# A change to a kernel

A Trainium2 kernel in raw Bass. Each change is traced through the code before it is run; then its result is given, and at the end why.

## The inputs

The reference program's inputs, by name, type and shape:

~~~text
L0_attn_out: float32 [16, 512, 128]
L0_attn_W_write: float32 [128, 128]
L0_attn_W_read: float32 [128, 128]
L0_attn_decay: float32 [2]
L0_attn_log_alpha: float32 [2]
L0_ffn_router_w: float32 [8, 128]
L0_ffn_w1: float32 [8, 256, 128]
L0_ffn_b1: float32 [8, 256]
L0_ffn_w2: float32 [8, 128, 256]
L0_ffn_b2: float32 [8, 128]
L0_c: float32 [16, 128]
L0_wmod: float32 [128, 768]
~~~

## The kernel

This version passes the check below. Parts that the changes do not touch are left out, as marked.

~~~python
from contextlib import ExitStack
import concourse.bass as bass
from concourse import mybir
F32 = mybir.dt.float32
F32R = mybir.dt.float32r
U32 = mybir.dt.uint32
ALU = mybir.AluOpType
ACT = mybir.ActivationFunctionType
P = 128
EPS = 1e-5
GATE_FLOOR = 0.25
E_CONST = 2.718281828459045
SA, CA, GA, SB, CB, GB = range(6)
HALVES = 2
class Batch:
    def __init__(self, pair, k=0):
        self.n = pair * 2 + k
        self.par = k % 2
        self.half = pair + k // 2
    def next(self):
        later = Batch(0, 0)
        later.n, later.par, later.half = self.n + 1, 1 - self.par, self.half + self.par
        return later
def wait(engine, semaphore, value):
    if isinstance(value, int) and value <= 0:
        return
    engine.wait_ge(semaphore, value)
def stand_alone(engine, passed):
    engine.sem_inc(passed, 1)
def adaln_retention_moe(nc, x, w_write, w_read, decay, log_alpha, router_w, w1, b1, w2, b2, c, wmod, out):
    B, T, D = x.shape
    H = decay.shape[0]
    DH = D // H
    E, F = b1.shape
    NC = T // P
    NM = 6
    NG = 3
    EH = E * HALVES
    assert D == P and F == HALVES * P and T == 512 and H == 2 and EH == 16 and B % 2 == 0
    LAST = (B - 4) // 2
    PIECES = 4
    EP = E // PIECES
    gates_dram = nc.dram_tensor("gate_rows_dram", [NG, B, P], F32, kind="Internal").ap()
    combine_dram = nc.dram_tensor("combine_rows", [2, NC, E, P], F32, kind="Internal").ap()
    with ExitStack() as ctx:
        def sb(name, shape, dt=F32):
            return ctx.enter_context(nc.sbuf_tensor(name, shape, dt))
        def psum(name, shape):
            return ctx.enter_context(nc.psum_tensor(name, shape, F32))
        def sem(name):
            return ctx.enter_context(nc.semaphore(name))
# ... lines 52 to 85 left out
        wwt = sb("wwt", [P, P])
        wrt = sb("wrt", [P, P])
        wrt_g = sb("wrt_g", [P, P])
        rwt = sb("rwt", [P, E])
        b1t = sb("b1t", [P, EH])
        b2t = sb("b2t", [P, E])
        w1_raw = sb("w1_raw", [P, EH, P])
        w2_raw = sb("w2_raw", [P, E, F])
        w1_hi = sb("w1_hi", [P, EH, P], F32R)
        w1_lo = sb("w1_lo", [P, EH, P], F32R)
        w2_hi = sb("w2_hi", [P, EH, P], F32R)
        w2_lo = sb("w2_lo", [P, EH, P], F32R)
        cur = sb("cur", [P, 2, NM])
        gate_rows = sb("gate_rows", [P, 2, NG, P])
        x_in = sb("x_in", [P, 2, T])
        stats = sb("stats", [P, 2, NC, 6])
        moments = sb("moments", [P, 2, NC, 2])
        var_eps = sb("var_eps", [P, 2, NC])
        rstd = sb("rstd", [P, 2, NC])
        minus_mean = sb("minus_mean", [P, 2, NC])
        xhat = sb("xhat", [P, 2, T])
        h_t = sb("h_t", [P, T + 1])
        h_tok = sb("h_tok", [P, T])
        x_base = sb("x_base", [P, T])
        v_sb = sb("v_sb", [P, T])
        kept = sb("kept", [P, H, T])
        wk_g = sb("wk_g", [P, 3 * P])
        rk_g = sb("rk_g", [P, 3 * P])
        state = sb("state", [P, 3, P])
        r_t = sb("r_t", [P, T])
        x1 = sb("x1", [P, 2, T])
# ... lines 117 to 120 left out
        top_val = sb("top_val", [P, NC, 8])
        top_idx = sb("top_idx", [P, NC, 8], U32)
        top_f = sb("top_f", [P, NC, 2])
        gap = sb("gap", [P, NC])
# ... lines 125 to 136 left out
        f_t = sb("f_t", [P, T])
        out_sb = sb("out_sb", [P, 2, T])
        ps_mid = [psum(f"ps_mid{i}", [P, T]) for i in range(2)]
        ps_y = [psum(f"ps_y{i}", [P, T]) for i in range(2)]
# ... lines 141 to 144 left out
        N_SMALL = 5
        N_DECAY = 1 + 2 * H
# ... lines 147 to 151 left out
        w2_loaded = sem("w2_loaded")
        x_loaded = [sem(f"x_loaded{i}") for i in range(2)]
        s_pool = sem("pool_const")
        exp_c_ready = sem("exp_c_ready")
        exp_decay_ready = sem("exp_decay_ready")
        log_gamma_ready = sem("log_gamma_ready")
        mask_powers = sem("mask_powers")
        powers_ready = sem("powers_ready")
        silu_ready = sem("silu_ready")
        silu_copied = sem("silu_copied")
        gamma_ready = sem("gamma_ready")
        lag_clipped = sem("lag_clipped")
        small_ready = sem("small_weights_ready")
        s_dve0 = sem("dve_setup_steps")
        s_turn = sem("small_weights_turned")
        s_mask = sem("masks_ready")
        gate_cols_ready = sem("gate_cols_ready")
        gate_rows_turned = sem("gate_rows_turned")
        gate_rows_copied = sem("gate_rows_copied")
        gate_rows_stored = sem("gate_rows_stored")
        rows_loaded = [sem(f"gate_rows_loaded{i}") for i in range(2)]
        x_rows = x.rearrange("b (c p) d -> b p c d", p=P)
        out_rows = out.rearrange("b (c p) d -> b p c d", p=P)
        def chunks(ap):
            return ap.rearrange("p (c d) -> p c d", d=P)
        combine_loaded = [[sem(f"combine_loaded{i}_{j}") for j in range(PIECES)] for i in range(2)]
        out_stored = [sem(f"out_stored{i}") for i in range(2)]
        combine_stored = sem("combine_stored")
        xhat_turned = sem("xhat_turned")
        scores_ready = sem("scores_ready")
        values_ready = sem("values_ready")
        updates_ready = sem("updates_ready")
        reads_ready = sem("reads_ready")
        mixed_ready = sem("mixed_ready")
        xhat2_turned = sem("xhat2_turned")
        logits_ready = sem("logits_ready")
        combine_turned = sem("combine_turned")
        ffn_turned = sem("ffn_turned")
# ... lines 190 to 208 left out
        states_ready = sem("states_ready")
        x1_ready = sem("x1_ready")
        h2_lo_ready = sem("h2_lo_ready")
        logits_copied = sem("logits_copied")
# ... lines 213 to 220 left out
        f_scaled = sem("f_scaled")
        out_ready = sem("out_ready")
        eps_added = [sem(f"eps_added{i}") for i in range(2)]
        rstd_ready = [sem(f"rstd_ready{i}") for i in range(2)]
        normalized = [sem(f"normalized{i}") for i in range(2)]
        pool_passed = sem("pool_passed")
        rk_scaled = sem("rk_scaled")
        h_tok_step = sem("h_tok_step")
        base_step = sem("base_step")
        wrt_gated = sem("wrt_gated")
        gap_exp_ready = sem("gap_exp_ready")
        y_added = sem("y_added")
        ROUTER_STEPS = 7
        START = 12
        PREPARE = ({}, {0: (0, 1), 1: (2, 3), 6: (4, 5), 7: (6, 7)})
        BUSY_FIRST = 8
        BUSY = ({13: 6, 15: 3}, {0: 3, 1: 3, 2: 5, 8: 13, 9: 5, 11: 4})
        def first(a):
            return isinstance(a.n, int) and a.n == 0
        def blocks_of(q):
            hi, lo = (w1_hi, w1_lo) if q < 4 else (w2_hi, w2_lo)
            es = slice(4 * (q % 4), 4 * (q % 4) + 4)
            return (ps_mid + ps_y)[q % 4], hi[:, es, :], lo[:, es, :]
        def last_one(a):
            return isinstance(a.n, int) and a.n == B - 1
        def last_two(a):
            return isinstance(a.n, int) and a.n >= B - 2
        def do_parts(k, side, *groups):
            for a, table in groups:
                if a is not None:
                    for part in table.get((k, side), ()):
                        part(a)
        def run_slots(engine, slot):
            slot(None, None, Batch(0, 0), None, PREPARE[0], BUSY[0])
            slot(None, Batch(0, 0), Batch(0, 1), None, PREPARE[1], BUSY[1])
            slot(Batch(0, 0), Batch(0, 1), Batch(0, 2), None)
            for k in (1, 2):
                slot(Batch(0, k), Batch(0, k + 1), Batch(0, k + 2), Batch(0, k - 1))
            with engine.Fori(1, LAST, 1) as pair:
                for k in (1, 2):
                    slot(Batch(pair, k), Batch(pair, k + 1), Batch(pair, k + 2), Batch(pair, k - 1))
            slot(Batch(LAST, 1), Batch(LAST, 2), Batch(LAST, 3), Batch(LAST, 0))
            slot(Batch(LAST, 2), Batch(LAST, 3), None, Batch(LAST, 1))
            slot(Batch(LAST, 3), None, None, Batch(LAST, 2))
            slot(None, None, None, Batch(LAST, 3))
        with nc.Block() as block:
            @block.sync
            def _(sp):
                sp.dma_start(c_sb[:], c).then_inc(s_c, 16)
                sp.dma_start(chunks(x_in[:, 0, :]), x_rows[0]).then_inc(x_loaded[0], 16)
                sp.dma_start(wmod_sb[:], wmod).then_inc(s_wmod, 16)
                sp.dma_start(decay_all[:], decay.partition_broadcast(P)).then_inc(s_decay, 16)
                for h in range(H):
                    rows = slice(h * DH, (h + 1) * DH)
                    sp.dma_start(decay_row[rows, :], decay[h:h + 1].partition_broadcast(DH)).then_inc(s_decay, 16)
                    sp.dma_start(alpha_row[rows, :], log_alpha[h:h + 1].partition_broadcast(DH)).then_inc(s_decay, 16)
                for dst, src in ((ww_sb, w_write), (wr_sb, w_read), (rw_sb, router_w), (b2_sb, b2)):
                    sp.dma_start(dst[:], src).then_inc(s_small, 16)
                sp.dma_start(b1_sb[:], b1.rearrange("e (a f) -> (e a) f", a=HALVES)).then_inc(s_small, 16)
                sp.dma_start(chunks(x_in[:, 1, :]), x_rows[1]).then_inc(x_loaded[1], 16)
                for q in range(4):
                    es = slice(4 * q, 4 * q + 4)
                    sp.dma_start(w1_raw[:, es, :],
                                 w1.rearrange("e (a f) h -> f (e a) h", a=HALVES)[:, es, :]).then_inc(w1_loaded, 16)
                def hold(semaphore, value):
                    wait(sp, semaphore, value)
                    stand_alone(sp, sp_passed)
                def load_gate_rows(a):
                    sp.dma_start(gate_rows[:, a.par, :, :],
                                 gates_dram[:, a.n, :].partition_broadcast(P)).then_inc(rows_loaded[a.par], 16)
                def load_x(a):
                    hold(x1_ready, a.n - 1)
                    load_gate_rows(a)
                    sp.dma_start(chunks(x_in[:, a.par, :]), x_rows[a.n]).then_inc(x_loaded[a.par], 16)
                def store(f):
                    hold(out_ready, f.n + 1)
                    sp.dma_start(out_rows[f.n], chunks(out_sb[:, f.par, :])).then_inc(out_stored[f.par], 16)
                def spread_combine(a):
                    hold(combine_copied, a.n + 1)
                    for j in range(PIECES):
                        hold(combine_loaded[a.par][j], 16 * a.half)
                    sp.dma_start(combine_dram[a.par].rearrange("c e t -> (c e) t"),
                                 combine_t[:]).then_inc(combine_stored, 16)
                    hold(combine_stored, 16 * (a.n + 1))
                    hold(y_weighted, E * (a.n - 1))
                    for j in range(PIECES):
                        es = slice(j * EP, (j + 1) * EP)
                        sp.dma_start(combine_all[:, a.par, :, es, :],
                                     combine_dram[a.par, :, es, :].partition_broadcast(P)).then_inc(
                                         combine_loaded[a.par][j], 16)
                def slot(b, late, early, f, prepare={}, busy={}):
                    if f is not None:
                        store(f)
                    if late is not None and early is not None and not last_one(early):
                        load_x(early.next())
                    if late is not None:
                        spread_combine(late)
                hold(gate_rows_copied, 1)
                sp.dma_start(gates_dram.rearrange("j b d -> (j b) d"), gate_rows_all[:]).then_inc(gate_rows_stored, 16)
                hold(gate_rows_stored, 16)
                for k in range(2):
                    load_gate_rows(Batch(0, k))
                for q in range(4):
                    es = slice(2 * q, 2 * q + 2)
                    sp.dma_start(w2_raw[:, es, :], w2.rearrange("e h f -> h e f")[:, es, :]).then_inc(w2_loaded, 16)
                run_slots(sp, slot)
                for i in range(2):
                    sp.wait_ge(out_stored[i], 16 * (B // 2))
            @block.tensor
            def _(pe):
                mm, turn = nc.tensor.matmul, nc.tensor.transpose
                def w1_block(m, k):
                    if k == 0:
                        if first(m):
                            pe.wait_ge(weights_lo, 8)
                        pe.wait_ge(h2_hi_ready, m.n + 1)
                        pe.wait_ge(h2_lo_ready, m.n + 1)
                    wait(pe, g_hi_ready, EH * m.n + k - 1)
                    dst = ps_mid[k % 2][:]
                    mm(dst, w1_hi[:, k, :], h2_hi[:, m.par, :], start=True, stop=False)
                    mm(dst, w1_hi[:, k, :], h2_lo[:, m.par, :], start=False, stop=False)
                    mm(dst, w1_lo[:, k, :], h2_hi[:, m.par, :], start=False, stop=True).then_inc(mid_ready, 1)
                def w2_block(b, k):
                    e = k // 2
                    if k % 2 == 0:
                        wait(pe, y_weighted, E * b.n + e - 1)
                    pe.wait_ge(g_lo_ready, EH * b.n + k + 1)
                    dst = ps_y[e % 2][:]
                    mm(dst, w2_hi[:, k, :], g_hi[:, k % 4, :], start=(k % 2 == 0), stop=False)
                    mm(dst, w2_hi[:, k, :], g_lo[:, k % 4, :], start=False, stop=False)
                    mm(dst, w2_lo[:, k, :], g_hi[:, k % 4, :], start=False, stop=(k % 2 == 1)).then_inc(y_parts, 1)
                def keep_busy(n, bank=ps_y[1]):
                    for _ in range(n):
                        mm(bank[:, 0:P], ident[:], ident[:], start=True, stop=True)
                def turn_four(dst, src, done):
                    for i in range(NC):
                        last = turn(dst[:, i * P:(i + 1) * P], src[:, i * P:(i + 1) * P], ident[:])
                    last.then_inc(done, 1)
                def turn_small_weights():
                    pe.wait_ge(s_small, 16 * N_SMALL)
                    turn(bank2[:, 0:P], ww_sb[:], ident[:])
                    turn(bank2[:, P:2 * P], wr_sb[:], ident[:])
                    turn(bank2[:, 256:256 + E], rw_sb[:], ident[0:E, 0:E])
                    turn(bank2[:, 272:272 + EH], b1_sb[:], ident[0:EH, 0:EH])
                    turn(bank2[:, 288:288 + E], b2_sb[:], ident[0:E, 0:E]).then_inc(s_turn, 1)
                def turn_gates():
                    pe.wait_ge(gate_cols_ready, 1)
                    turn(bank3[0:NG * B, P:2 * P], gate_cols[:].rearrange("p j b -> p (j b)"),
                         ident[:]).then_inc(gate_rows_turned, 1)
                def turn_xhat(a):
                    pe.wait_ge(normalized[0], a.n + 1)
                    wait(pe, x1_ready, a.n)
                    turn_four(bank0, xhat[:, 0, :], xhat_turned)
                    if first(a):
                        turn_small_weights()
                        turn_gates()
                def turn_ffn(f):
                    pe.wait_ge(f_scaled, f.n + 1)
                    if not last_two(f):
                        pe.wait_ge(values_copied, f.n + 3)
                    else:
                        pe.wait_ge(logits_copied, B)
                    turn_four(bank1, f_t, ffn_turned)
                def scores(a):
                    pe.wait_ge(h_ready, a.n + 1)
                    if first(a):
                        pe.wait_ge(gate_rows_copied, 1)
                        pe.wait_ge(small_ready, 1)
# ... lines 389 to 396 left out
                def values(a):
                    wait(pe, logits_copied, a.n)
                    for i in range(NC):
                        last = mm(bank1[:, i * P:(i + 1) * P], h_t[:, i * P + 1:(i + 1) * P + 1], wwt[:],
                                  start=True, stop=True)
                    last.then_inc(values_ready, 1)
                def updates(a):
                    pe.wait_ge(wk_scaled, a.n + 1)
                    pe.wait_ge(values_copied, a.n + 1)
                    pe.wait_ge(scores_masked, a.n + 1)
                    for i in range(NC - 1):
                        last = mm(bank2[:, i * P:(i + 1) * P], wk_g[:, i * P:(i + 1) * P], v_sb[:, i * P:(i + 1) * P],
                                  start=True, stop=True)
                    last.then_inc(updates_ready, 1)
# ... lines 411 to 422 left out
                def mix(a):
                    pe.wait_ge(reads_copied, a.n + 1)
                    pe.wait_ge(wrt_gated, a.n + 1)
                    for i in range(NC):
                        cols = slice(i * P, (i + 1) * P)
                        last = mm(bank0[:, cols], r_t[:, cols], wrt_g[:], start=True, stop=True)
                    last.then_inc(mixed_ready, 1)
                def turn_xhat2(a):
                    pe.wait_ge(normalized[1], a.n + 1)
                    turn_four(bank2, xhat[:, 1, :], xhat2_turned)
                def router(a):
                    pe.wait_ge(h2_ready, a.n + 1)
                    wait(pe, out_ready, a.n - 1)
                    for i in range(NC):
                        last = mm(bank1[:, i * E:(i + 1) * E], h2[:, i * P:(i + 1) * P], rwt[:], start=True, stop=True)
                    last.then_inc(logits_ready, 1)
                def turn_combine(a):
                    pe.wait_ge(combine_ready, a.n + 1)
                    if not last_one(a):
                        pe.wait_ge(scores_masked, a.n + 2)
                    turn(bank3[0:NC * E, 0:P], combine[:].rearrange("p c e -> p (c e)"),
                         ident[:]).then_inc(combine_turned, 1)
                def turn_weights(q):
                    bank, _, _ = blocks_of(q)
                    pe.wait_ge(w1_loaded if q < 4 else w2_loaded, 64)
                    wait(pe, weights_lo, q - 3)
                    for j in range(4):
                        eh = 4 * (q % 4) + j
                        src = w1_raw[:, eh, :] if q < 4 else w2_raw[:, eh // 2, (eh % 2) * P:(eh % 2 + 1) * P]
                        last = turn(bank[:, j * P:(j + 1) * P], src, ident[:])
                    last.then_inc(weights_turned, 1)
# ... lines 454 to 456 left out
                ffn_parts = {(2, 2): (turn_ffn,)}
                def slot(b, late, early, f, prepare={}, busy={}):
                    for k in range(EH):
                        def parts(side):
                            do_parts(k, side, (f, ffn_parts), (late, late_parts), (early, early_parts))
                        parts(0)
                        if b is not None and k + 2 < EH:
                            w1_block(b, k + 2)
                        elif late is not None and b is not None and k + 2 >= EH:
                            w1_block(late, k + 2 - EH)
                        elif late is not None and b is None and k == START:
                            w1_block(late, 0)
                            w1_block(late, 1)
                        parts(1)
                        keep_busy(busy.get(k, 0), ps_y[1] if late is None or k < 2 else bank3)
                        for q in prepare.get(k, ()):
                            turn_weights(q)
                        if b is not None:
                            w2_block(b, k)
                        parts(2)
                pe.wait_ge(s_pool, 2)
                keep_busy(BUSY_FIRST)
                pe.wait_ge(silu_ready, 1)
# ... lines 480 to 488 left out
            def _(act):
                def hidden(m, k):
                    s = EH * m.n + k
                    act.wait_ge(mid_ready, s + 1)
                    wait(act, g_lo_ready, s - 3)
                    nc.scalar.activation(g[:, k % 4, :], ps_mid[k % 2][:], ACT.Gelu,
                                         bias=b1t[:, k:k + 1]).then_inc(g_ready, 1)
                    wait(act, y_parts, s - 3)
                    nc.scalar.activation(g_hi[:, k % 4, :], ps_mid[k % 2][:], ACT.Gelu,
                                         bias=b1t[:, k:k + 1]).then_inc(g_hi_ready, 1)
# ... lines 499 to 509 left out
                def decay_powers():
                    act.wait_ge(log_gamma_ready, 1)
                    act.wait_ge(lag_clipped, 1)
                    for h in range(H):
                        nc.scalar.activation(mask[:, h, :], lag[:], ACT.Exp, scale=loggam[:, h:h + 1]).then_inc(mask_powers, 1)
                    act.wait_ge(s_pool, 4)
                    for h in range(H):
                        nc.scalar.activation(wk_decay[:, :, h * DH:(h + 1) * DH],
# ... lines 518 to 522 left out
                def copy_values(a):
                    act.wait_ge(values_ready, a.n + 1)
                    wait(act, reads_ready, a.n)
                    nc.scalar.activation(v_sb[:], bank1[:], ACT.Copy).then_inc(values_copied, 1)
                def copy_reads(a):
                    act.wait_ge(reads_ready, a.n + 1)
                    wait(act, mixed_ready, a.n)
                    nc.scalar.activation(r_t[:, 1:T], bank3[:, 0:T - 1], ACT.Copy).then_inc(reads_copied, 1)
                    if first(a):
                        load_gelu()
                def modulated_h2(a):
                    act.wait_ge(xhat2_turned, a.n + 1)
                    wait(act, logits_ready, a.n)
                    wait(act, h2_lo_ready, a.n)
                    bias, scale = cur[:, a.par, SB:SB + 1], cur[:, a.par, CB:CB + 1]
                    nc.scalar.activation(h2[:], bank2[:], ACT.Identity, bias=bias, scale=scale).then_inc(h2_ready, 1)
                    wait(act, mid_ready, EH * (a.n - 1))
                    nc.scalar.activation(h2_hi[:, a.par, :], bank2[:], ACT.Identity, bias=bias,
                                         scale=scale).then_inc(h2_hi_ready, 1)
                def load_gelu():
                    nc.scalar.activation(gelu_warm[:], loggam[:], ACT.Gelu)
                def copy_combine(a):
                    act.wait_ge(combine_turned, a.n + 1)
                    wait(act, combine_stored, 16 * a.n)
                    nc.scalar.activation(combine_t[:], bank3[0:NC * E, 0:P], ACT.Copy).then_inc(combine_copied, 1)
                def weights_high(q):
                    bank, hi, _ = blocks_of(q)
                    act.wait_ge(weights_turned, q + 1)
                    nc.scalar.activation(hi, chunks(bank[:]), ACT.Copy).then_inc(weights_hi, 1)
                late_parts = {(1, 1): (copy_reads,), (9, 1): (modulated_h2,), (14, 1): (copy_combine,)}
                early_parts = {(7, 1): (modulated_h,), (13, 1): (copy_values,)}
                ffn_parts = {}
                def slot(b, late, early, f, prepare={}, busy={}):
                    for k in range(EH):
                        def parts(side):
                            do_parts(k, side, (f, ffn_parts), (late, late_parts), (early, early_parts))
                        parts(0)
                        if b is not None and k + 2 < EH:
                            hidden(b, k + 2)
                        elif late is not None and b is not None and k + 2 >= EH:
                            hidden(late, k + 2 - EH)
                        elif late is not None and b is None and k == START:
                            hidden(late, 0)
                            hidden(late, 1)
                        parts(1)
                        for q in prepare.get(k, ()):
                            weights_high(q)
                        parts(2)
# ... lines 571 to 580 left out
            def _(dve):
                tt, ts, stt = nc.vector.tensor_tensor, nc.vector.tensor_scalar, nc.vector.scalar_tensor_tensor
                def split(m, k):
                    s = EH * m.n + k
                    dve.wait_ge(g_hi_ready, s + 1)
                    wait(dve, y_parts, s - 3)
                    tt(g_lo[:, k % 4, :], g[:, k % 4, :], g_hi[:, k % 4, :].bitcast(F32),
                       ALU.subtract).then_inc(g_lo_ready, 1)
                def weigh(b, e):
                    dve.wait_ge(y_parts, EH * b.n + 2 * e + 2)
                    if e % EP == 0:
                        dve.wait_ge(combine_loaded[b.par][e // EP], 16 * (b.half + 1))
                    wait(dve, y_added, (E - 1) * b.n + {0: -1, 1: 0, 2: 1}.get(e, e - 2))
                    stt(out=chunks(y_w[:, e % 2, :]), in0=chunks(ps_y[e % 2][:]), scalar=b2t[:, e:e + 1],
                        in1=combine_all[:, b.par, :, e, :], op0=ALU.add, op1=ALU.mult).then_inc(y_weighted, 1)
                def statistics(a, which, src):
                    for i in range(NC):
                        last = nc.vector.bn_stats(stats[:, which, i, :], src[:, i * P:(i + 1) * P])
                    last.then_inc(ln_stats[which], 1)
                def aggregate(a, which):
                    dve.wait_ge(ln_stats[which], a.n + 1)
                    wait(dve, normalized[which], a.n)
                    stand_alone(dve, dve_passed)
                    for i in range(NC):
                        last = nc.vector.bn_aggr(moments[:, which, i, :], stats[:, which, i, :])
                    last.then_inc(ln_moments[which], 1)
                def start(a):
                    if not first(a):
                        first_statistics(a)
                def first_statistics(a):
                    dve.wait_ge(x_loaded[a.par], 16 * (a.half + 1))
                    statistics(a, 0, x_in[:, a.par, :])
                def aggregate_x(a):
                    if not first(a):
                        aggregate(a, 0)
                def pick_modulation(a):
                    if first(a):
                        modulation()
                    wait(dve, h2_hi_ready, a.n - 1)
                    nc.vector.tensor_copy(cur[:, a.par, :], mods[:, a.n, :]).then_inc(cur_ready, 1)
                    if first(a):
                        gate_columns()
                        small_weights()
                def mask_scores(a):
                    dve.wait_ge(scores_ready, a.n + 1)
                    if first(a):
                        dve.wait_ge(s_mask, H)
                        dve.wait_ge(powers_ready, 1)
                    wait(dve, reads_ready, a.n)
                    tt(kept[:, 0, :], bank2[:], mask[:, 0, :], ALU.mult)
                    tt(kept[:, 1, :], bank3[:], mask[:, 1, :], ALU.mult).then_inc(scores_masked, 1)
                def scale_wk(a):
                    dve.wait_ge(h_tok_step, 2 * (a.n + 1))
                    wait(dve, updates_ready, a.n)
                    tt(chunks(wk_g[:]), chunks(h_tok[:, 0:3 * P]), wk_decay[:], ALU.mult).then_inc(wk_scaled, 1)
                def states(a):
                    dve.wait_ge(updates_ready, a.n + 1)
                    wait(dve, reads_ready, a.n)
                    tt(state[:], chunks(bank2[:, 0:3 * P]), same_head[:], ALU.mult).then_inc(updates_masked, 1)
                    dve.wait_ge(updates_masked, a.n + 1)
                    for i in (1, 2):
                        stt(out=state[:, i, :], in0=state[:, i - 1, :], scalar=chunk_decay[:], in1=state[:, i, :],
                            op0=ALU.mult, op1=ALU.add).then_inc(states_ready, 1)
                        dve.wait_ge(states_ready, 2 * a.n + i)
                def residual(a):
                    dve.wait_ge(mixed_ready, a.n + 1)
                    dve.wait_ge(base_step, 2 * (a.n + 1))
                    wait(dve, out_ready, a.n - 1)
                    tt(x1[:, a.par, :], x_base[:], bank0[:], ALU.add).then_inc(x1_ready, 1)
                def statistics_x1(a):
                    dve.wait_ge(x1_ready, a.n + 1)
                    statistics(a, 1, x1[:, a.par, :])
                def aggregate_x1(a):
                    aggregate(a, 1)
                def route(a):
# ... lines 656 to 659 left out
                    wait(dve, gap_ready, a.n)
                    stand_alone(dve, dve_passed)
                    for i in range(NC):
                        last = nc.vector.max(top_val[:, i, :], logits[:, i, :])
# ... lines 664 to 678 left out
                def route_end(a):
                    done = ROUTER_STEPS * a.n
                    dve.wait_ge(gap_exp_ready, a.n + 1)
                    ts(gap_sum[:], gap_exp[:], 1.0, None, ALU.add).then_inc(router_step, 1)
                    dve.wait_ge(router_step, done + 5)
                    nc.vector.reciprocal(probs[:, 0, :], gap_sum[:]).then_inc(router_step, 1)
                    dve.wait_ge(router_step, done + 6)
                    tt(probs[:, 1, :], probs[:, 0, :], gap_exp[:], ALU.mult).then_inc(router_step, 1)
                    dve.wait_ge(router_step, done + 7)
                    for j in range(2):
                        last = tt(hot[:, j, :, :], hot[:, j, :, :],
                                  probs[:, j, :].unsqueeze(2).to_broadcast([P, NC, E]), ALU.mult)
                    last.then_inc(hot_scaled, 1)
                    dve.wait_ge(hot_scaled, a.n + 1)
                    wait(dve, combine_turned, a.n)
                    tt(combine[:], hot[:, 0, :, :], hot[:, 1, :, :], ALU.add).then_inc(combine_ready, 1)
                def weigh_last(f):
                    weigh(f, E - 1)
                def scale_ffn(f):
                    dve.wait_ge(y_added, (E - 1) * (f.n + 1))
                    ts(f_t[:], y_sum[:], mods[:, f.n, GB:GB + 1], None, ALU.mult).then_inc(f_scaled, 1)
                def finish(f):
                    dve.wait_ge(ffn_turned, f.n + 1)
                    wait(dve, out_stored[f.par], 16 * f.half)
                    tt(out_sb[:, f.par, :], x1[:, f.par, :], bank1[:], ALU.add).then_inc(out_ready, 1)
                def modulation():
                    dve.wait_ge(s_turn, 2)
                    nc.vector.tensor_copy(mods[:].rearrange("p b j -> p j b"),
                                          bank3[:, 0:NM * B].rearrange("p (j b) -> p j b", j=NM)).then_inc(s_dve0, 1)
                    dve.wait_ge(s_dve0, 5)
                    for j in (CA, CB):
                        nc.vector.tensor_scalar(mods[:, :, j], mods[:, :, j], 1.0, None, ALU.add)
                    gates = ((0, GA), (1, GB))
                    for i, j in gates:
                        nc.vector.tensor_scalar(gate_tmp[:, i, 0, :], mods[:, :, j], -1.0, None, ALU.mult)
                        last = nc.vector.tensor_scalar(gate_tmp[:, i, 1, :], mods[:, :, j], 0.0, 2.0, ALU.is_ge, ALU.mult)
                    last.then_inc(s_dve0, 1)
                    dve.wait_ge(s_dve0, 6)
                    for i, j in gates:
                        last = nc.vector.tensor_tensor(gate_tmp[:, i, 2, :], gate_tmp[:, i, 0, :], mods[:, :, j], ALU.max)
                    last.then_inc(s_dve0, 1)
                    dve.wait_ge(s_dve0, 7)
                    for i, j in gates:
                        last = nc.vector.tensor_scalar(gate_tmp[:, i, 3, :], gate_tmp[:, i, 2, :], GATE_FLOOR, None, ALU.max)
                    last.then_inc(s_dve0, 1)
                    dve.wait_ge(s_dve0, 8)
                    for i, j in gates:
                        last = nc.vector.scalar_tensor_tensor(out=mods[:, :, j], in0=gate_tmp[:, i, 1, :], scalar=-1.0,
                                                              in1=gate_tmp[:, i, 3, :], op0=ALU.add, op1=ALU.mult)
                    last.then_inc(s_dve0, 1)
                    dve.wait_ge(s_dve0, 9)
                def gate_columns():
                    for j, part in enumerate((GA, CA, SA)):
                        last = nc.vector.tensor_copy(gate_cols[:, j, :], mods[:, :, part])
                    last.then_inc(gate_cols_ready, 1)
                def small_weights():
                    dve.wait_ge(s_turn, 3)
                    nc.vector.tensor_copy(wwt[:], bank2[:, 0:P])
                    nc.vector.tensor_scalar(wrt[:], bank2[:, P:2 * P], alpha_row[:], None, ALU.mult)
                    nc.vector.tensor_copy(rwt[:], bank2[:, 256:256 + E])
                    nc.vector.tensor_copy(b1t[:], bank2[:, 272:272 + EH])
                    nc.vector.tensor_copy(b2t[:], bank2[:, 288:288 + E]).then_inc(small_ready, 1)
                def weights_low(q):
                    bank, hi, lo = blocks_of(q)
                    dve.wait_ge(weights_hi, q + 1)
                    tt(lo, chunks(bank[:]), hi.bitcast(F32), ALU.subtract).then_inc(weights_lo, 1)
                late_parts = {(3, 2): (residual,), (5, 1): (statistics_x1,), (6, 1): (aggregate_x1,),
                              (11, 1): (route,), (13, 1): (route_indices, route_end,)}
                early_parts = {(0, 2): (start,), (1, 1): (aggregate_x,), (6, 1): (pick_modulation,),
                               (13, 1): (mask_scores,), (14, 2): (scale_wk,), (15, 1): (states,)}
                ffn_parts = {(0, 0): (weigh_last,), (2, 0): (scale_ffn,), (3, 1): (finish,)}
                weigh_at = {2: 0, 4: 1, 6: 2, 8: 3, 10: 4, 12: 5, 14: 6}
                def slot(b, late, early, f, prepare={}, busy={}):
                    for k in range(EH):
                        def parts(side):
                            do_parts(k, side, (f, ffn_parts), (late, late_parts), (early, early_parts))
                        parts(0)
                        if b is not None and k + 1 < EH:
                            split(b, k + 1)
                        elif late is not None and k + 1 == EH:
                            split(late, 0)
                        parts(1)
                        if b is not None and k in weigh_at:
                            weigh(b, weigh_at[k])
                        parts(2)
                        for q in prepare.get(k, ()):
                            weights_low(q)
# ... lines 766 to 771 left out
                dve.wait_ge(exp_c_ready, 1)
                nc.vector.tensor_scalar(silu_c[:, 1, :], silu_c[:, 0, :], 1.0, None, ALU.add).then_inc(s_dve0, 1)
                dve.wait_ge(s_dve0, 2)
                nc.vector.reciprocal(silu_c[:, 2, :], silu_c[:, 1, :]).then_inc(s_dve0, 1)
# ... lines 776 to 781 left out
                dve.wait_ge(exp_decay_ready, 1)
                nc.vector.tensor_scalar(dtmp[:, 1, :], dtmp[:, 0, :], 1.0, None, ALU.add).then_inc(s_dve0, 1)
                dve.wait_ge(s_dve0, 4)
                nc.vector.reciprocal(dtmp[:, 2, :], dtmp[:, 1, :]).then_inc(gamma_ready, 1)
                dve.wait_ge(s_pool, 3)
                nc.vector.tensor_scalar(lag[:], lag[:], 0.0, None, ALU.max).then_inc(lag_clipped, 1)
                run_slots(dve, slot)
            @block.gpsimd
            def _(pool):
                def add_last(f):
                    add_y(f, E - 1)
                def normalize(a, which, src, turned):
                    pool.wait_ge(ln_moments[which], a.n + 1)
                    nc.gpsimd.tensor_tensor(var_eps[:, which, :], moments[:, which, :, 1], eps_tile[:],
                                            ALU.add).then_inc(eps_added[which], 1)
                    pool.wait_ge(eps_added[which], a.n + 1)
                    nc.gpsimd.tensor_tensor(rstd[:, which, :], var_eps[:, which, :], minus_half[:], ALU.pow)
# ... lines 799 to 809 left out
                    last.then_inc(normalized[which], 1)
                def normalize_x(a):
                    normalize(a, 0, x_in[:, a.par, :], xhat_turned)
                def normalize_x1(a):
                    normalize(a, 1, x1[:, a.par, :], xhat2_turned)
                def split_h2(a):
                    pool.wait_ge(h2_hi_ready, a.n + 1)
                    wait(pool, mid_ready, EH * (a.n - 1))
                    nc.gpsimd.tensor_tensor(h2_lo[:, a.par, :], h2[:], h2_hi[:, a.par, :].bitcast(F32),
                                            ALU.subtract).then_inc(h2_lo_ready, 1)
                def triangle():
                    for h in range(H):
                        pool.wait_ge(mask_powers, h + 1)
                        nc.gpsimd.affine_select(out=mask[:, h, :], in_=mask[:, h, :], compare_op=ALU.is_gt, fill=0.0,
                                                base=0, pattern=[[0, NC], [1, P]], channel_multiplier=-1).then_inc(s_mask, 1)
                def scale_h(a):
                    pool.wait_ge(h_ready, a.n + 1)
                    if first(a):
                        triangle()
                        pool.wait_ge(powers_ready, 1)
                    wait(pool, reads_ready, a.n)
                    nc.gpsimd.tensor_tensor(rk_g[:], h_t[:, 1 + P:1 + T], rk_decay[:], ALU.mult).then_inc(rk_scaled, 1)
                def gate_read(a):
                    pool.wait_ge(rows_loaded[a.par], 16 * (a.half + 1))
                    wait(pool, mixed_ready, a.n)
                    if first(a):
                        pool.wait_ge(small_ready, 1)
                    nc.gpsimd.tensor_tensor(wrt_g[:], wrt[:], gate_rows[:, a.par, 0, :], ALU.mult).then_inc(wrt_gated, 1)
                def row(a, j):
                    return gate_rows[:, a.par, j, :].unsqueeze(1).to_broadcast([P, NC, P])
                def modulate_tokens(a):
                    pool.wait_ge(rows_loaded[a.par], 16 * (a.half + 1))
                    pool.wait_ge(normalized[0], a.n + 1)
                    wait(pool, wk_scaled, a.n)
                    wait(pool, base_step, 2 * a.n)
                    nc.gpsimd.tensor_tensor(chunks(h_tok[:]), chunks(xhat[:, 0, :]), row(a, 1), ALU.mult).then_inc(h_tok_step, 1)
                    pool.wait_ge(h_tok_step, 2 * a.n + 1)
                    nc.gpsimd.tensor_tensor(chunks(h_tok[:]), chunks(h_tok[:]), row(a, 2), ALU.add).then_inc(h_tok_step, 1)
                def base_x(a):
                    wait(pool, x1_ready, a.n)
                    pool.wait_ge(h_tok_step, 2 * (a.n + 1))
                    nc.gpsimd.tensor_tensor(chunks(x_base[:]), chunks(h_tok[:]), row(a, 0), ALU.mult).then_inc(base_step, 1)
                    pool.wait_ge(base_step, 2 * a.n + 1)
                    nc.gpsimd.tensor_tensor(x_base[:], x_base[:], x_in[:, a.par, :], ALU.add).then_inc(base_step, 1)
                def exp_gap(a):
                    pool.wait_ge(gap_ready, a.n + 1)
                    wait(pool, combine_ready, a.n)
                    nc.gpsimd.tensor_tensor(gap_exp[:], e_base[:], gap[:], ALU.pow).then_inc(gap_exp_ready, 1)
                def add_y(b, e):
                    n = (E - 1) * b.n + e
                    pool.wait_ge(y_weighted, E * b.n + e + 1)
                    if e == 1:
                        wait(pool, f_scaled, b.n)
                        nc.gpsimd.tensor_tensor(y_sum[:], y_w[:, 0, :], y_w[:, 1, :], ALU.add).then_inc(y_added, 1)
                    else:
                        pool.wait_ge(y_added, n - 1)
                        nc.gpsimd.tensor_tensor(y_sum[:], y_sum[:], y_w[:, e % 2, :], ALU.add).then_inc(y_added, 1)
                late_parts = {(6, 0): (normalize_x1,), (9, 1): (split_h2,), (11, 0): (exp_gap,)}
                early_parts = {(1, 1): (normalize_x,), (11, 1): (scale_h,), (12, 0): (modulate_tokens,),
                               (14, 0): (gate_read,), (14, 1): (base_x,)}
                ffn_parts = {(0, 1): (add_last,)}
                add_at = {4: 1, 6: 2, 8: 3, 10: 4, 12: 5, 14: 6}
                def slot(b, late, early, f, prepare={}, busy={}):
                    for k in range(EH):
                        def parts(side):
                            do_parts(k, side, (f, ffn_parts), (late, late_parts), (early, early_parts))
                        parts(0)
                        if b is not None and k in add_at:
                            add_y(b, add_at[k])
                        parts(1)
                        parts(2)
                nc.gpsimd.memset(ones[:], 1.0).then_inc(s_pool, 1)
                nc.gpsimd.memset(minus_half[:], -0.5)
                nc.gpsimd.memset(eps_tile[:], EPS)
                nc.gpsimd.memset(zeros[:], 0.0)
                nc.gpsimd.memset(e_base[:], E_CONST)
                pool.wait_ge(s_pool, 1)
                nc.gpsimd.affine_select(out=ident[:], in_=ones[:], compare_op=ALU.is_equal, fill=0.0, base=0,
                                        pattern=[[-1, P]], channel_multiplier=1).then_inc(s_pool, 1)
                nc.gpsimd.iota(lag[:], pattern=[[0, NC], [1, P]], base=-1, channel_multiplier=-1,
                               allow_small_or_imprecise_dtypes=True).then_inc(s_pool, 1)
                nc.gpsimd.iota(steps[:], pattern=[[0, 3], [1, P]], base=0, channel_multiplier=0,
                               allow_small_or_imprecise_dtypes=True)
                nc.gpsimd.iota(back[:], pattern=[[0, 3 * DH]], base=P - 1, channel_multiplier=-1,
                               allow_small_or_imprecise_dtypes=True)
                nc.gpsimd.iota(expert_ids[:], pattern=[[0, NC], [1, E]], base=0, channel_multiplier=0,
                               allow_small_or_imprecise_dtypes=True).then_inc(s_pool, 1)
                pool.wait_ge(s_pool, 4)
                run_slots(pool, slot)
_INS = ["L0_attn_out", "L0_attn_W_write", "L0_attn_W_read", "L0_attn_decay", "L0_attn_log_alpha",
        "L0_ffn_router_w", "L0_ffn_w1", "L0_ffn_b1", "L0_ffn_w2", "L0_ffn_b2", "L0_c", "L0_wmod"]
def kernel(**inputs):
    import numpy as np
    import concourse.bacc as bacc
    from concourse.bass_utils import run_bass_kernel_spmd
    nc = bacc.Bacc("TRN2", target_bir_lowering=False, num_devices=1)
    arrays, args = {}, []
    for name in _INS:
        a = np.ascontiguousarray(inputs[name])
        arrays[f"in_{name}"] = a
        args.append(nc.dram_tensor(f"in_{name}", a.shape, mybir.dt.from_np(a.dtype), kind="ExternalInput").ap())
    shape = inputs["L0_attn_out"].shape
    out = nc.dram_tensor("out_0", shape, F32, kind="ExternalOutput").ap()
    adaln_retention_moe(nc, *args, out)
    r = run_bass_kernel_spmd(nc, [arrays], core_ids=[0])
    return r.results[0]["out_0"]
~~~

## The check

Each version is built for the chip and then run in the instruction-level simulator with its race detector on. The run must end, and the outputs must be finite and agree with the reference within bounds. A version can fail by a data race, a semaphore race, a deadlock, NaN or inf, wrong values, a read of memory that it has not written, or a refusal by the build. The simulator fills memory that was never written with NaN and refuses most reads of bytes that still belong to an earlier tile.

## Change 1, to the kernel above

~~~diff
--- before.py
+++ after.py
@@ -4,6 +4,7 @@
 F32 = mybir.dt.float32
 F32R = mybir.dt.float32r
 U32 = mybir.dt.uint32
+I32 = mybir.dt.int32
 ALU = mybir.AluOpType
 ACT = mybir.ActivationFunctionType
 P = 128
@@ -98,6 +99,9 @@
         cur = sb("cur", [P, 2, NM])
         gate_rows = sb("gate_rows", [P, 2, NG, P])
         x_in = sb("x_in", [P, 2, T])
+        in_rows = sb("in_rows", [P, NC], I32)
+        out_rows_at = sb("out_rows_at", [P, NC], I32)
+        batch_step = sb("batch_step", [P, NC], I32)
         stats = sb("stats", [P, 2, NC, 6])
         moments = sb("moments", [P, 2, NC, 2])
         var_eps = sb("var_eps", [P, 2, NC])
@@ -170,8 +174,12 @@
         gate_rows_copied = sem("gate_rows_copied")
         gate_rows_stored = sem("gate_rows_stored")
         rows_loaded = [sem(f"gate_rows_loaded{i}") for i in range(2)]
-        x_rows = x.rearrange("b (c p) d -> b p c d", p=P)
-        out_rows = out.rearrange("b (c p) d -> b p c d", p=P)
+        rows_gathered = sem("rows_gathered")
+        rows_scattered = sem("rows_scattered")
+        in_rows_ready = sem("in_rows_ready")
+        out_rows_ready = sem("out_rows_ready")
+        x_rows = x.rearrange("b t d -> (b t) d")
+        out_rows = out.rearrange("b t d -> (b t) d")
         def chunks(ap):
             return ap.rearrange("p (c d) -> p c d", d=P)
         combine_loaded = [[sem(f"combine_loaded{i}_{j}") for j in range(PIECES)] for i in range(2)]
@@ -267,7 +275,6 @@
             @block.sync
             def _(sp):
                 sp.dma_start(c_sb[:], c).then_inc(s_c, 16)
-                sp.dma_start(chunks(x_in[:, 0, :]), x_rows[0]).then_inc(x_loaded[0], 16)
                 sp.dma_start(wmod_sb[:], wmod).then_inc(s_wmod, 16)
                 sp.dma_start(decay_all[:], decay.partition_broadcast(P)).then_inc(s_decay, 16)
                 for h in range(H):
@@ -277,7 +284,6 @@
                 for dst, src in ((ww_sb, w_write), (wr_sb, w_read), (rw_sb, router_w), (b2_sb, b2)):
                     sp.dma_start(dst[:], src).then_inc(s_small, 16)
                 sp.dma_start(b1_sb[:], b1.rearrange("e (a f) -> (e a) f", a=HALVES)).then_inc(s_small, 16)
-                sp.dma_start(chunks(x_in[:, 1, :]), x_rows[1]).then_inc(x_loaded[1], 16)
                 for q in range(4):
                     es = slice(4 * q, 4 * q + 4)
                     sp.dma_start(w1_raw[:, es, :],
@@ -288,13 +294,9 @@
                 def load_gate_rows(a):
                     sp.dma_start(gate_rows[:, a.par, :, :],
                                  gates_dram[:, a.n, :].partition_broadcast(P)).then_inc(rows_loaded[a.par], 16)
-                def load_x(a):
+                def next_gate_rows(a):
                     hold(x1_ready, a.n - 1)
                     load_gate_rows(a)
-                    sp.dma_start(chunks(x_in[:, a.par, :]), x_rows[a.n]).then_inc(x_loaded[a.par], 16)
-                def store(f):
-                    hold(out_ready, f.n + 1)
-                    sp.dma_start(out_rows[f.n], chunks(out_sb[:, f.par, :])).then_inc(out_stored[f.par], 16)
                 def spread_combine(a):
                     hold(combine_copied, a.n + 1)
                     for j in range(PIECES):
@@ -309,10 +311,8 @@
                                      combine_dram[a.par, :, es, :].partition_broadcast(P)).then_inc(
                                          combine_loaded[a.par][j], 16)
                 def slot(b, late, early, f, prepare={}, busy={}):
-                    if f is not None:
-                        store(f)
                     if late is not None and early is not None and not last_one(early):
-                        load_x(early.next())
+                        next_gate_rows(early.next())
                     if late is not None:
                         spread_combine(late)
                 hold(gate_rows_copied, 1)
@@ -325,7 +325,7 @@
                     sp.dma_start(w2_raw[:, es, :], w2.rearrange("e h f -> h e f")[:, es, :]).then_inc(w2_loaded, 16)
                 run_slots(sp, slot)
                 for i in range(2):
-                    sp.wait_ge(out_stored[i], 16 * (B // 2))
+                    sp.wait_ge(out_stored[i], 16 * NC * (B // 2))
             @block.tensor
             def _(pe):
                 mm, turn = nc.tensor.matmul, nc.tensor.transpose
@@ -608,7 +608,7 @@
                     if not first(a):
                         first_statistics(a)
                 def first_statistics(a):
-                    dve.wait_ge(x_loaded[a.par], 16 * (a.half + 1))
+                    dve.wait_ge(x_loaded[a.par], 16 * NC * (a.half + 1))
                     statistics(a, 0, x_in[:, a.par, :])
                 def aggregate_x(a):
                     if not first(a):
@@ -699,7 +699,7 @@
                     ts(f_t[:], y_sum[:], mods[:, f.n, GB:GB + 1], None, ALU.mult).then_inc(f_scaled, 1)
                 def finish(f):
                     dve.wait_ge(ffn_turned, f.n + 1)
-                    wait(dve, out_stored[f.par], 16 * f.half)
+                    wait(dve, out_stored[f.par], 16 * NC * f.half)
                     tt(out_sb[:, f.par, :], x1[:, f.par, :], bank1[:], ALU.add).then_inc(out_ready, 1)
                 def modulation():
                     dve.wait_ge(s_turn, 2)
@@ -864,12 +864,38 @@
                     else:
                         pool.wait_ge(y_added, n - 1)
                         nc.gpsimd.tensor_tensor(y_sum[:], y_sum[:], y_w[:, e % 2, :], ALU.add).then_inc(y_added, 1)
+                def gather_x(a):
+                    pool.wait_ge(in_rows_ready, a.n + 1)
+                    wait(pool, x1_ready, a.n - 1)
+                    for i in range(NC):
+                        nc.gpsimd.indirect_dma_start(
+                            x_in[:, a.par, i * P:(i + 1) * P], None, x_rows,
+                            bass.IndirectOffsetOnAxis(in_rows[:, i:i + 1].bitcast(U32), 0),
+                            engine_sem=rows_gathered).then_inc(x_loaded[a.par], 16)
+                    pool.wait_ge(rows_gathered, NC * (a.n + 1))
+                    nc.gpsimd.tensor_tensor(in_rows[:], in_rows[:], batch_step[:], ALU.add).then_inc(in_rows_ready, 1)
+                def gather_next_x(a):
+                    if not last_one(a):
+                        gather_x(a.next())
+                def scatter_out(f):
+                    pool.wait_ge(out_ready, f.n + 1)
+                    pool.wait_ge(out_rows_ready, f.n + 1)
+                    for i in range(NC):
+                        nc.gpsimd.indirect_dma_start(
+                            out_rows, bass.IndirectOffsetOnAxis(out_rows_at[:, i:i + 1].bitcast(U32), 0),
+                            out_sb[:, f.par, i * P:(i + 1) * P], None,
+                            engine_sem=rows_scattered).then_inc(out_stored[f.par], 16)
+                    pool.wait_ge(rows_scattered, NC * (f.n + 1))
+                    nc.gpsimd.tensor_tensor(out_rows_at[:], out_rows_at[:], batch_step[:],
+                                            ALU.add).then_inc(out_rows_ready, 1)
                 late_parts = {(6, 0): (normalize_x1,), (9, 1): (split_h2,), (11, 0): (exp_gap,)}
-                early_parts = {(1, 1): (normalize_x,), (11, 1): (scale_h,), (12, 0): (modulate_tokens,),
+                early_parts = {(1, 1): (normalize_x,), (7, 2): (gather_next_x,), (11, 1): (scale_h,), (12, 0): (modulate_tokens,),
                                (14, 0): (gate_read,), (14, 1): (base_x,)}
-                ffn_parts = {(0, 1): (add_last,)}
+                ffn_parts = {(0, 1): (add_last,), (8, 2): (scatter_out,)}
                 add_at = {4: 1, 6: 2, 8: 3, 10: 4, 12: 5, 14: 6}
                 def slot(b, late, early, f, prepare={}, busy={}):
+                    if early is not None and first(early):
+                        gather_x(early)
                     for k in range(EH):
                         def parts(side):
                             do_parts(k, side, (f, ffn_parts), (late, late_parts), (early, early_parts))
@@ -894,7 +920,10 @@
                                allow_small_or_imprecise_dtypes=True)
                 nc.gpsimd.iota(expert_ids[:], pattern=[[0, NC], [1, E]], base=0, channel_multiplier=0,
                                allow_small_or_imprecise_dtypes=True).then_inc(s_pool, 1)
-                pool.wait_ge(s_pool, 4)
+                nc.gpsimd.iota(in_rows[:], pattern=[[P, NC]], base=0, channel_multiplier=1).then_inc(in_rows_ready, 1)
+                nc.gpsimd.iota(out_rows_at[:], pattern=[[P, NC]], base=0, channel_multiplier=1).then_inc(out_rows_ready, 1)
+                nc.gpsimd.iota(batch_step[:], pattern=[[0, NC]], base=T, channel_multiplier=0).then_inc(s_pool, 1)
+                pool.wait_ge(s_pool, 5)
                 run_slots(pool, slot)
 _INS = ["L0_attn_out", "L0_attn_W_write", "L0_attn_W_read", "L0_attn_decay", "L0_attn_log_alpha",
         "L0_ffn_router_w", "L0_ffn_w1", "L0_ffn_b1", "L0_ffn_w2", "L0_ffn_b2", "L0_c", "L0_wmod"]
~~~

### Trace

**Step 1, inventory.**
- `I32` is added.
- SBUF: `in_rows`, `out_rows_at`, `batch_step`, each [128, 4] int32, 16 bytes per partition.
- Semaphores: `rows_gathered`, `rows_scattered`, `in_rows_ready`, `out_rows_ready`. `x_rows` and `out_rows` become flat [B*512, 128] views.
- Sync: both initial loads of `x_in` go. `load_x` becomes `next_gate_rows` without its x load. `store` goes with its `hold(out_ready, ...)`. The final wait becomes `16 * NC * (B // 2)`.
- Vector: the `x_loaded` and `out_stored` waits are scaled by `NC`.
- Pool: `gather_x`, `gather_next_x` at (7, 2), `scatter_out` at (8, 2), a gather before the first slot, three iotas, and `s_pool` waited to 5.

**Step 2, index tables.** `iota(in_rows[:], pattern=[[P, NC]], base=0, channel_multiplier=1)` gives entry (p, i) = p + 128i. The old view `b (c p) d -> b p c d` put row 128c + p into chunk c. Gather i writes `x_in[:, a.par, i*P:(i+1)*P]`, which is chunk i. After n additions of `batch_step` = 512, the entry is 512n + 128i + p, row t of batch n in the flat view. The scatter table has the same form. Each DMA names 128 distinct rows, and its four siblings name other rows, so the Trainium skill's warning about repeated destination indices does not apply. The add has int32 inputs and output, which the skill's GPSIMD page gives as an exact integer add there. All operands are in SBUF.

**Step 3, who writes the tables before their first use?** The iota of `in_rows` raises `in_rows_ready` to 1, and `gather_x(Batch(0,0))` waits `in_rows_ready >= 1`. The iota of `out_rows_at` raises `out_rows_ready` to 1, and the first scatter waits for 1. `batch_step` raises `s_pool` to 5, and Pool waits for 5 before `run_slots`. Earlier waits for 2, 3 and 4 keep their producers, since the new increment follows those of ident, lag and expert_ids.

**Step 4, can an add overwrite offsets still being read?** Each indirect DMA names `engine_sem=rows_gathered`, and the add follows `pool.wait_ge(rows_gathered, NC * (a.n + 1))`. Batch 0 waits for 4, batch 1 for 8, batch n for 4(n+1). With one increment per DMA once its offsets have been consumed, the wait needs every gather so far. The add raises `in_rows_ready` to n+2, and gather n+1 waits for n+2. This covers the read after write between Q7 cores that the skill warns about. The scatters repeat the pattern with `rows_scattered` and `out_rows_ready`. The printed code leaves the exact meaning of `engine_sem` to the builder, and the counts agree with its apparent use.

**Step 5, gather order and number.** The first slot has early = 0: `gather_x(0)` before its loop, then at k=7 `gather_x(1)`. The next slot has early = 1 and gathers 2. In the loop with pair=1, k=1, early is Batch(1,3): n=5, par 1, half 2. Its `next` has n=6, par 0, half 3, which is right. With k=2, early is n=6, half 3, and `next` has n=7, par 1, half 3. The last trip has pair = LAST-1 and early n = 2*LAST+2 = B-2, so it gathers B-1. The slot after has early = B-1, and `last_one` stops it. Each batch is gathered once, in increasing n, as the running table needs.

**Step 6, is `x_in` free when it is overwritten?** `gather_x(a)` waits `x1_ready >= a.n - 1`, so the residual of batch a.n-2 is complete. That residual waited `base_step` 2(a.n-1), hence for `base_x`, the last reader of that half. `base_x` waits for `h_tok_step`, which follows `normalized[0]`, which follows the moments and statistics. For batch 2 the value is 1; for batches 0 and 1 no earlier reader exists. The old load used the same count, and the chain holds from Pool's queue too.

**Step 7, arrival of x.** Four DMAs of 16 give 64 per batch of one parity. Batch 0 waits `16*4*1` = 64, batch 2 waits 128, batch 6 waits 256. Could a later batch's partial increments meet the wait? Batch a+2 of that parity is issued only after x1 of a, which depends on the full wait for a. The four DMAs in flight share a semaphore, but only their full total is waited for. The first batch's call to `first_statistics` lies in left-out lines; the function itself carries the new count. The two Pool readers of `x_in` are ordered behind Vector's statistics.

**Step 8, output path.** `finish(f)` raises `out_ready` to f.n+1, and the scatter waits for that. It rewrites `out_sb[:, f.par]` only after `out_stored[f.par] >= 64 * f.half`. For f=0 and 1 this is skipped; for f=2 it is 64, all four scatters of batch 0. Batch 4 is not scattered before `finish(4)`, which needs 128, so its increments cannot meet an earlier wait. At the end each parity has B/2 batches, 64 each, equal to `16 * NC * (B // 2)`. The final Sync wait therefore covers every write.

**Step 9, does Pool now block in a cycle?** At k=7 it waits for `x1_ready >= early.n`, the residual of late, which Vector issues at (3, 2). That needs `base_step` of late, done by Pool in the previous slot. Pool's own `normalize_x1` at (6, 0) already depends on this x1. At k=8 it waits for `finish(f)` at Vector (3, 1), behind `turn_ffn` at (2, 2), `scale_ffn` at (2, 0), `weigh_last` and Pool's `add_last` at (0, 1). All of Pool's share comes before k=8. `turn_ffn` with f = n waits for `values_copied` n+3, the values of batch n+2, which is late here and was early in the previous slot. For the last two it waits for `logits_copied` B, from the slot where late was B-1. `finish` needs stores two batches old, issued in earlier slots. The last slot has f alone and Pool still runs k=8. At the start, `gather_x(0)` waits for nothing but Pool's own iota and its own four gathers. No cycle forms.

**Step 10, what went with Sync's removed waits?** Does `spread_combine` need the old hold on `out_ready`? It has its own holds: `combine_copied`, `combine_loaded` at 16*half, `combine_stored` and `y_weighted` at E*(a.n-1), which frees the half of `combine_all` used by a.n-2. The gate row load keeps `hold(x1_ready, a.n - 1)`, and its readers `gate_read`, `modulate_tokens` and `base_x` come before that x1. `gates_dram` is loaded after `hold(gate_rows_stored, 16)`.

**Step 11, legality.** The indirect DMAs are issued from Pool, where the skill puts indirect transfers. Dtypes match on both sides, F32 to F32, and offsets are a [128, 1] column seen as uint32. The largest index used is 512B-1; the value after the final add is never used. The three new tensors hold 48 bytes per partition.

**Step 12, weighing.** The riskiest new access is the in-place rewrite of the offset tables beside the gathers and scatters. It is closed by the waits on `rows_gathered` and `rows_scattered` at NC*(n+1) and the ready counts of n+1. A residual risk is how the detector attributes indirect writes to `out` among four scatters in flight, though their rows are disjoint. The forecast is a pass.

Verdict before the run: it passes the check (chance of passing: 80 in 100).

### Result

The version failed with a data race.

~~~text
RaceCondition: Single-core race (core 0)
WRITE(in_rows) without proper synchronization with prior op READ(in_rows) that updates x_loaded0 to 16, but this WRITE only waited on x_loaded0 >= 0.
Prior Instruction I-4644 :  PL DMACopy out=[dt.float32@x_in_set:[[1024, 128], [1, 128]]] in=[dt.float32@in_L0_attn_out_set:[[128, 8192], [1, 128]], dt.uint32@in_rows_set:[[4, 128], [1, 1]], R[Pool_last_index_4642]] queue=qPoolDynamic mode=Copy oob_is_err=True cce_op=AluOpType.bypass single_packet=False ant_dge_precooked=False  update:S[x_loaded0]+=16 update:S[rows_gathered]++1
Current Instruction I-4655 :  PL TensorTensor wait:S[rows_gathered]>=4 out=[dt.int32@in_rows_set:[[4, 128], [1, 4]]] in=[dt.int32@in_rows_set:[[4, 128], [1, 4]], dt.int32@batch_step_set:[[4, 128], [1, 4]]] op=AluOpType.add  update:S[in_rows_ready]++1
~~~

## Trying a fix

The add in `gather_x` writes `in_rows` while the first gather of batch 0 may still be reading it. The prior DMACopy reads one `in_rows` column and raises `x_loaded0` from 0 to 16; the TensorTensor waits only for `rows_gathered` >= 4, which is `NC * (a.n + 1)` at n = 0. The DMA also raises `rows_gathered` through `engine_sem`, but the message does not accept that count as the end of the read. Step 4 relied on it. A repair has to wait for the DMAs' completion before the add: four increments of 16 make `16 * NC * (a.half + 1)` on `x_loaded[a.par]`, 64 here. `scatter_out` has the same slip with `out_rows_at`, so it needs that count on `out_stored[f.par]`. Waiting immediately before each add keeps the running tables.

~~~diff
--- before.py
+++ after.py
@@ -874,4 +874,5 @@
                             engine_sem=rows_gathered).then_inc(x_loaded[a.par], 16)
                     pool.wait_ge(rows_gathered, NC * (a.n + 1))
+                    pool.wait_ge(x_loaded[a.par], 16 * NC * (a.half + 1))
                     nc.gpsimd.tensor_tensor(in_rows[:], in_rows[:], batch_step[:], ALU.add).then_inc(in_rows_ready, 1)
                 def gather_next_x(a):
@@ -887,4 +888,5 @@
                             engine_sem=rows_scattered).then_inc(out_stored[f.par], 16)
                     pool.wait_ge(rows_scattered, NC * (f.n + 1))
+                    pool.wait_ge(out_stored[f.par], 16 * NC * (f.half + 1))
                     nc.gpsimd.tensor_tensor(out_rows_at[:], out_rows_at[:], batch_step[:],
                                             ALU.add).then_inc(out_rows_ready, 1)
~~~

Each add now follows the full completion of its four DMAs, so no offset read is left open. The next batch of one parity is issued later on Pool, so its increments cannot fill these counts. The DMAs need nothing after issue, so no cycle forms. The remaining risk is that the detector takes each scatter as a write of all of `out` and reports the four in flight against one another; that lowers the chance noticeably. Chance of passing: 71 in 100.

The patched version passed the check.

The run confirms that the pair of completion waits satisfies the check; it tested neither hunk alone, and the patched version was not run on a chip. It cures the reported fault and keeps the change whole. It gives up an overlap: Pool now waits for each batch's gathers or scatters to land before its next work, though each add is needed only before the next batch's indirect DMAs.

## Why change 1 failed

An indirect DMA's read of its offsets ends, for the checker, with the DMA's completion update; the engine count does not order a later write to the table. That rule comes from the message. The Trainium skill's page "DMA: Bandwidth & Descriptors" agrees with it: the ordering that a kernel author has is the full completion increment. Before the change these lines used plain DMAs, with no offset table in SBUF to rewrite.

Whether a chip is harmed is unclear: Pool's Q7 cores build the descriptors, and the printed lines do not show whether the offsets are consumed before the engine increment. If they are, the added waits serve only the check.

The trace in hindsight. Step 4 went wrong. It wrote "With one increment per DMA once its offsets have been consumed, the wait needs every gather so far", assumed that meaning of `engine_sem`, admitted that the exact meaning was left to the builder, and still closed on matching counts. The count of 4 was right; what it proves about the read was never established.

The printed code gave each gather a second update, `.then_inc(x_loaded[a.par], 16)`, and the add had no wait on it, so the missing wait showed before the run.

Step 12 named the right access as the riskiest, then called it closed by the same engine counts and put the leftover risk on writes to `out`. Step 2 also miscounted: four DMAs serve a batch, so each has three siblings, not four; nothing turned on it. The scatter table has the same pattern, with `rows_scattered` before the add into `out_rows_at`. It would likely have given a second report of the same kind (not run alone), and the patched version adds a wait on `out_stored` there.

To carry over. When an indirect DMA's offset table is rewritten in place, check that the rewrite is ordered after the full completion of every DMA that reads the bytes it rewrites. A matching count on an issuing-engine semaphore does not show the checker that the offset read has ended.
